# A change to a kernel

A Trainium2 kernel in raw Bass. Each change is traced through the code before it is run; then its result is given, and at the end why.

## The inputs

From the reference program:

~~~python
kernel_name = 'mk_xattn_ffn_d2_seqx_r4_b95a49'
~~~

The reference program's inputs, by name, type and shape:

~~~text
x: float32 [4, 512, 512]
ctx_512: float32 [4, 512, 128]
mask_SxS2_bk1: bool [512, 512]
mask_BxS2_bf0: bool [4, 512]
L0_xattn_Wq: float32 [128, 128]
L0_xattn_bq: float32 [128]
L0_xattn_Wk: float32 [128, 128]
L0_xattn_bk: float32 [128]
L0_ffn_w_gate: float32 [1408, 512]
L0_ffn_w_up: float32 [1408, 512]
L0_ffn_w_down: float32 [512, 1408]
L0_ffn_up_reorder_index: int32 [512]
L0_ffn_down_reorder_index: int32 [1408]
L1_xattn_Wq: float32 [2048, 512]
L1_xattn_w_kc_q: float32 [16, 128, 384]
L1_xattn_w_kc_kv: float32 [16, 128, 128]
L1_xattn_W_qr: float32 [16, 384, 64]
L1_xattn_W_kr: float32 [16, 128, 64]
L1_xattn_Wo: float32 [512, 2048]
L1_ffn_Wr: float32 [32, 512]
L1_ffn_U: float32 [32, 512, 16]
L1_ffn_V: float32 [32, 16, 512]
L1_ffn_attr: float32 [32, 32]
L1_ffn_Wa: float32 [1, 32]
~~~

## The kernel

This version passes the check below. Parts that the changes do not touch are left out, as marked.

~~~python
from contextlib import ExitStack
import numpy as np
import concourse.bass as bass
from concourse import mybir
P = 128
B, S, D = 4, 512, 512
T = B * S
NT = T // P
TPB = S // P
KC = D // P
DC = 128
FF = 1408
# ... lines 13 to 26 left out
    def sb(name, shape, dt=F32):
        return ctx.enter_context(nc.sbuf_tensor(name, shape, dt))
    def ps(name, shape, dt=F32):
        return ctx.enter_context(nc.psum_tensor(name, shape, dt))
    def sem(name):
        return ctx.enter_context(nc.semaphore(name))
# ... lines 33 to 39 left out
def after(eng, sem, value):
    if not isinstance(value, int) or value > 0:
        eng.wait_ge(sem, value)
# ... lines 43 to 46 left out
def stage_masked_attention(nc, sem, d, x_res, mean, rstd, ident, w_in):
    with ExitStack() as ctx:
        sb, ps, _ = ring(ctx, nc)
# ... lines 50 to 73 left out
        w_loaded = sem("a_w_loaded")
# ... lines 75 to 80 left out
        k_mm = sem("a_k_mm")
        k_ready = sem("a_k_ready")
        q_mm = sem("a_q_mm")
# ... lines 84 to 102 left out
        def _(sp):
            sp.dma_start(wT[:, 0, :], d["L0_WqT"]).then_inc(w_loaded, 16)
            sp.dma_start(wT[:, 1, :], d["L0_WkT"]).then_inc(w_loaded, 16)
            sp.dma_start(bias_qk[:, 0:1], d["L0_xattn_bq"].rearrange("(p o) -> p o", o=1)).then_inc(w_loaded, 16)
            sp.dma_start(bias_qk[:, 1:2], d["L0_xattn_bk"].rearrange("(p o) -> p o", o=1)).then_inc(w_loaded, 16)
            sp.dma_start(ctxT[:], d["ctxT"]).then_inc(w_loaded, 16)
# ... lines 109 to 117 left out
        def _(pool):
            pool.memset(ident[:], 0.0).then_inc(id_zero, 1)
# ... lines 120 to 134 left out
            for n in range(TPB, NT):
                pool.wait_ge(z_done, n - TPB + 1)
                pool.tensor_tensor(both_bias[:, n % TPB, :], mask_bias[:, n % TPB, :], pad_bias[:, n // TPB, :], ALU.add).then_inc(both_made, 1)
                for _ in range(2):
                    if gathers:
                        row, w, c = gathers.pop(0)
                        pool.indirect_dma_start(w_in["raw"][:, row, :], None, d[w],
                                                bass.IndirectOffsetOnAxis(ap=w_in["idx"][:, c:c + 1], axis=0)).then_inc(w_in["gathered"], 16)
        @block.tensor
        def _(pe):
            def queries(b):
                after(pe, q_ready, b)
                cols = ctxT[:, b * S:(b + 1) * S] if isinstance(b, int) else ctxT[:, bass.ds(b * S, S)]
                pe.matmul(ps_q[:], wT[:, 0, :], cols, start=True, stop=True).then_inc(q_mm, 1)
# ... lines 149 to 159 left out
            pe.wait_ge(w_loaded, 80)
            queries(0)
            for b in range(B):
                after(pe, k_ready, b - 1)
                pe.matmul(ps_k[:, b % 2, :], wT[:, 1, :], ctxT[:, b * S:(b + 1) * S], start=True, stop=True).then_inc(k_mm, 1)
# ... lines 165 to 169 left out
        def _(act):
            def keep_queries(b):
                act.wait_ge(q_mm, b + 1)
# ... lines 173 to 179 left out
            act.wait_ge(w_loaded, 80)
            keep_queries(0)
            for b in range(B):
                act.wait_ge(k_mm, b + 1)
                act.activation(kT[:, b, :], ps_k[:, b % 2, :], ACT.Identity, bias=bias_qk[:, 1:2]).then_inc(k_ready, 1)
            act.wait_ge(m_loaded, 32)
            act.activation(mask_bias[:], mask8[:], ACT.Copy, scale=MASKED).then_inc(bias_made, 1)
            act.activation(pad_bias[:], pad8[:], ACT.Copy, scale=MASKED).then_inc(bias_made, 1)
# ... lines 188 to 197 left out
        def _(dve):
# ... lines 199 to 216 left out
            def tile(n, t, b):
                s = t % 2
                after(dve, z_scaled, n - 1)
                dve.tensor_scalar(xn[:, s, :], tile_or(x_res, n), column(mean, n), column(rstd, n),
                                  ALU.subtract, ALU.mult).then_inc(xn_done, 1)
# ... lines 222 to 245 left out
def stage_quantize(nc, sem, d, x_res, mean, rstd, w_guT, w_dT, scale_rows, ident_b, qT, out_scale, w_in):
    N = 2 * FC
    with ExitStack() as ctx:
        sb, ps, _ = ring(ctx, nc)
        raw, raw_d, gathered, down_loaded = w_in["raw"], w_in["raw_d"], w_in["gathered"], w_in["down_loaded"]
# ... lines 251 to 342 left out
        def _(act):
            def scale_chunk(kind, c, slot):
# ... lines 345 to 351 left out
                act.activation(v[:, columns(kind, slot)], src, ACT.Copy, scale=by).then_inc(scaled, 1)
# ... lines 353 to 364 left out
            def centre(n):
                act.wait_ge(scaled, n + 1)
                act.activation(tile_or(raw, n), tile_or(x_res, n), ACT.Identity, bias=column(neg_mean, n)).then_inc(centred, 1)
# ... lines 368 to 370 left out
            act.activation(scaleT[:], ps_st[:, :P], ACT.Copy).then_inc(scaleT_done, 1)
# ... lines 372 to 403 left out
        def _(dve):
# ... lines 405 to 416 left out
            dve.tensor_reduce(top[:, :N], raw[:], AX_X, ALU.max, apply_absolute_value=True).then_inc(maxima, 1)
# ... lines 418 to 428 left out
            def round_chunk(kind, c, slot):
# ... lines 430 to 432 left out
                dve.tensor_tensor(q[:, cols], v[:, cols], e[:, cols], ALU.subtract).then_inc(rounded, 1)
            for kind in (WEIGHTS, TOKENS, DOWN):
                if kind is TOKENS:
                    for h in range(2):
                        tiles = slice(h * NT // 2, (h + 1) * NT // 2)
                        dve.wait_ge(centred, (h + 1) * NT // 2)
                        dve.tensor_reduce(tok_top[:, tiles], raw[:, tiles, :], AX_X, ALU.max, apply_absolute_value=True).then_inc(maxima, 1)
# ... lines 440 to 453 left out
def stage_quantized_gated(nc, sem, d, x_res, w_guT, w_dT, scale_rows, ident_b, qT, out_scale, x_out, load_next):
    with ExitStack() as ctx:
        sb, ps, _ = ring(ctx, nc)
# ... lines 457 to 519 left out
        def _(act):
            def step(n, s):
# ... lines 522 to 524 left out
                if runs(n, -2):
                    after(act, down_mm, n - 3)
                    for g, (a, b) in enumerate(TURNS):
                        act.wait_ge(hturned, 2 * (n - 2) + g + 1)
                        act.activation(hqT[:, s, a:b, :], ps_t[:, :(b - a) * P].rearrange("p (c n) -> p c n", n=P), ACT.Copy).then_inc(hqT_done, 1)
                if runs(n, 0):
                    act.wait_ge(htops, 4 * n + 3)
                    act.activation(gate[:, s, :], gate[:, s, :], ACT.Copy, scale=htop[:, s, 2:3]).then_inc(hscaled, 1)
# ... lines 533 to 574 left out
        def _(dve):
# ... lines 576 to 581 left out
            def step(n, s):
# ... lines 583 to 603 left out
                if runs(n, -1):
                    dve.wait_ge(hshifted, n)
                    after(dve, hturned, 2 * (n - 2))
                    dve.tensor_tensor(hq[:, 1 - s, :], gate[:, 1 - s, :], he[:, 1 - s, :], ALU.subtract).then_inc(hrounded, 1)
            steps(dve, step)
            dve.wait_ge(x_done, NT)
def weight_buffers(sb, sem):
    return {
        "idx": sb("w_idx", [P, FC], I32),
        "raw": sb("w_raw", [P, 2 * FC, D]),
# ... lines 614 to 618 left out
H = 16
HP = H // 2
R = 64
CQ = 384
QC = CQ // P
NP_ = B * HP
HALF = R
def scratch(nc, name, shape):
    return nc.dram_tensor(name, shape, F32).ap()
def one(a, n):
    names = "bcdefg"[:len(a.shape) - 1]
    spaced = " ".join(names)
    return a[bass.ds(n, 1)].rearrange(f"a {spaced} -> (a {names[0]}) {spaced[2:]}") if not isinstance(n, int) else a[n]
HEAD_WEIGHTS = (("cqT", QC * P), ("wqr", QC * R), ("wq", D), ("wkv", DC), ("woT", D))
HEAD_WIDTH = sum(width for _, width in HEAD_WEIGHTS)
def head_buffers(sb, sem):
    return {
# ... lines 636 to 645 stand in the diff
    sp.dma_start(h_in["w"][:, par].rearrange("p h n -> p (h n)"), one(d["head_weights"], i)).then_inc(h_in["w_loaded"][par], 16)
def load_heads(sp, d, h_in):
# ... lines 648 to 668 stand in the diff
        mv = sb("p_mv", [P, NT, 2])
        var_eps = sb("p_vareps", [P, NT])
        m_half = sb("p_mhalf", [P, NT])
        ps_m = ps("p_psm", [P, 2, 512])
        ps_a = ps("p_psa", [P, KC, 2, R])
# ... lines 674 to 678 left out
        kv_lo = sem("p_kv_lo")
        kv_turned = sem("p_kv_turned")
        kvT_hi = sem("p_kvT_hi")
# ... lines 682 to 695 stand in the diff
        b_lo = sem("p_b_lo")
        halves = sem("p_halves")
        stats_done = sem("p_stats_done")
# ... lines 699 to 704 left out
        def steps(eng, step):
            for i in range(B):
                step(i, i % 2)
            with eng.Fori(B // 2, HP // 2) as k:
                step(2 * k, 0)
                step(2 * k + 1, 1)
        def weights(par, h, name, chunks=None):
# ... lines 712 to 716 left out
            a = h_in["w"][:, par, h, start:start + width]
            return a if chunks is None else a.rearrange("p (c n) -> p c n", c=chunks)
        block = ctx.enter_context(nc.Block())
        @block.sync
        def _(sp):
            xT_dram = scr["xT"].rearrange("b p (c a t n) -> b t p c a n", c=KC, a=2, t=TPB)
            def step(i, par, load=True):
                if load:
# ... lines 725 to 732 stand in the diff
                    sp.dma_start(one(xT_dram, i // 2)[slot].rearrange("p c a n -> p (c a) n"),
                                 xT[:, slot].rearrange("p c a n -> p (c a) n").bitcast(F32)).then_inc(xT_stored[slot], 16)
            for i in range(B):
                step(i, i % 2)
            with sp.Fori(B // 2, HP // 2 - 1) as k:
                step(2 * k, 0)
                step(2 * k + 1, 1)
            for i in range(HP - 2, HP):
# ... lines 741 to 747 stand in the diff
        @block.gpsimd
        def _(pool):
            pool.memset(m_half[:], -0.5).then_inc(halves, 1)
            pool.wait_ge(kv_loaded, 48)
            for b in range(B):
                rows = kv[:, TPB * b:TPB * (b + 1), :]
                if b:
                    pool.wait_ge(rope_done, 4 * b)
                pool.tensor_tensor(rot[:, :, :DC // 2], rows[:, :, DC // 2:], sin[:, :, :DC // 2], ALU.mult).then_inc(rope_done, 1)
                pool.tensor_tensor(rot[:, :, DC // 2:], rows[:, :, :DC // 2], sin[:, :, DC // 2:], ALU.mult).then_inc(rope_done, 1)
                pool.wait_ge(rope_done, 4 * b + 2)
                pool.tensor_tensor(rows, rows, cos[:], ALU.mult).then_inc(rope_done, 1)
# ... lines 760 to 764 left out
                    pool.tensor_tensor(rstd[:], var_eps[:], m_half[:], ALU.pow).then_inc(rstd_done, 1)
            for b in range(B):
                pool.wait_ge(kv_lo, b + 1)
# ... lines 768 to 775 stand in the diff
                pe.wait_ge(w_loaded[par], 16 * (i // 2 + 1))
                for h in range(2):
                    after(pe, mid_done, 2 * i - 1 + h)
                    for c in range(QC):
                        ins = pe.matmul(ps_m[:, h, :R], weights(par, h, "cqT", QC)[:, c, :], weights(par, h, "wqr", QC)[:, c, :], start=(c == 0), stop=(c == QC - 1))
                    ins.then_inc(mid_mm, 1)
                for h in range(2):
# ... lines 783 to 789 stand in the diff
                ins.then_inc(a_mm, 1)
                for t in range(2):
                    pe.wait_ge(normed, 2 * i + t + 1)
                    after(pe, x_lo, 2 * i + t - 1)
                    for c in range(KC):
                        ins = pe.transpose(ps_t[:, t, c * P:(c + 1) * P], xn[:, t, c * P:(c + 1) * P], ident[:])
                    ins.then_inc(x_turned, 1)
                if isinstance(i, int):
                    pe.wait_ge(rope_done, 4 * i + 4)
                    after(pe, kvT_lo, i)
                    for t in range(TPB):
                        ins = pe.transpose(ps_k[:, t * P:(t + 1) * P], kv[:, TPB * i + t, :], ident[:])
                    ins.then_inc(kv_turned, 1)
# ... lines 803 to 811 stand in the diff
                    act.wait_ge(mid_mm, 2 * i + h + 1)
                    act.activation(mid[:, h, :], ps_m[:, h, :R], ACT.Copy).then_inc(mid_done, 1)
                for h in range(2):
                    act.wait_ge(b_mm, 2 * i + h + 1)
# ... lines 816 to 822 stand in the diff
                    after(act, xT_stored[slot], 16 * (i // 2))
                    act.activation(xT[:, slot, :, 0, :], ps_t[:, t, :].rearrange("p (c n) -> p c n", n=P), ACT.Copy).then_inc(x_hi, 1)
                if isinstance(i, int):
                    after(act, kv_stored, 16 * i)
                    act.wait_ge(rope_done, 4 * i + 4)
                    act.activation(kvs[:, 0], kv[:, TPB * i:TPB * (i + 1), :], ACT.Copy).then_inc(kv_hi, 1)
                    act.wait_ge(kv_turned, i + 1)
                    after(act, kvT_stored, 16 * i)
                    act.activation(kvTs[:, 0, :], ps_k[:], ACT.Copy).then_inc(kvT_hi, 1)
            steps(act, step)
        @block.vector
        def _(dve):
            for n in range(NT):
                dve.bn_stats(stats[:, n, :], x_res[:, n, :]).then_inc(stats_done, 1)
            for n in range(NT):
                dve.wait_ge(stats_done, n + 1)
                dve.bn_aggr(mv[:, n, :], stats[:, n, :]).then_inc(stats_done, 1)
# ... lines 840 to 849 stand in the diff
                    dve.tensor_tensor(tile_or(out_w[:, :, 1, :], 2 * i + h), ps_b[:, h, :],
                                      tile_or(out_w[:, :, 0, :], 2 * i + h).bitcast(F32), ALU.subtract).then_inc(b_lo, 1)
                if isinstance(i, int) and i == 0:
                    dve.wait_ge(rstd_done, 1)
                    dve.wait_ge(stats_done, 2 * NT + 2)
                for t in range(2):
# ... lines 856 to 863 stand in the diff
                    dve.tensor_tensor(xT[:, slot, :, 1, :], ps_t[:, t, :].rearrange("p (c n) -> p c n", n=P),
                                      xT[:, slot, :, 0, :].bitcast(F32), ALU.subtract).then_inc(x_lo, 1)
                if isinstance(i, int):
                    dve.wait_ge(kv_hi, i + 1)
                    dve.tensor_tensor(kvs[:, 1], kv[:, TPB * i:TPB * (i + 1), :], kvs[:, 0].bitcast(F32), ALU.subtract).then_inc(kv_lo, 1)
# ... lines 869 to 882 stand in the diff
        q_st = sb("l_qst", [P, 2, 2, S], F32R)
        k_st = sb("l_kst", [P, 2, 2, 2, S], F32R)
        prob = sb("l_prob", [P, 4, S])
# ... lines 886 to 891 left out
        ps_s = ps("l_pss", [P, 2, S])
        ps_p = ps("l_psp", [P, 2, S])
        ps_qk = ps("l_psqk", [P, S])
# ... lines 895 to 900 stand in the diff
        acc_loaded = [sem(f"l_acc_loaded{t}") for t in range(TPB)]
        acc_stored = [sem(f"l_acc_stored{t}") for t in range(TPB)]
        q_mm = sem("l_q_mm")
        k_mm = sem("l_k_mm")
# ... lines 905 to 919 left out
        def flat(a):
            letters = "bcdefg"[:len(a.shape) - 1]
            return a.rearrange(f"p {' '.join(letters)} -> p ({' '.join(letters)})").bitcast(F32)
        def iterations(eng, unit, tail):
            for j in range(UNITS):
                unit(0, j)
            with eng.Fori(1, ITERS - 1) as n:
                for j in range(UNITS):
                    unit(n, j)
            for j in range(UNITS):
                unit(ITERS - 1, j)
            for j in range(UNITS, UNITS + tail):
                unit(ITERS - 1, j)
        def lagged(n, j, lag):
            at = j - lag
            if isinstance(n, int) and n == 0 and at < 0:
                return None
            if at >= UNITS:
                return None
            return at
        def next_pair(n, j):
# ... lines 941 to 946 stand in the diff
                return None
            quad, i = at // 16, at % 16
            if isinstance(n, int) and n == ITERS - 1 and quad > 1:
                return None
            return quad, i // 4, i % 4
        block = ctx.enter_context(nc.Block())
# ... lines 953 to 960 stand in the diff
            def load_keys(b):
                sp.dma_start(flat(kvT), one(scr["kvT"], b)).then_inc(kvT_loaded, 16)
            x2 = scr["x2"].rearrange("(b t p) c -> b t p c", b=B, p=P)
            x3 = x_out.rearrange("(b t p) c -> b t p c", b=B, p=P)
# ... lines 965 to 968 left out
            sp.dma_start(flat(kv), scr["kv"][0]).then_inc(kv_loaded, 16)
            for t in range(TPB):
                sp.dma_start(acc[:, t, :], x2[0, t]).then_inc(acc_loaded[t], 16)
            def batch(b, first=False, last=False):
                if not first:
                    sp.wait_ge(c_mm, H * b)
                    sp.dma_start(flat(kv), one(scr["kv"], b)).then_inc(kv_loaded, 16)
                for p in range(HP):
                    if p == HP - 1 and not last:
# ... lines 978 to 984 stand in the diff
                    if not first and p in (1, 2):
                        for t in (2 * p - 2, 2 * p - 1):
                            swap(b, t)
            def swap(b, t):
                sp.wait_ge(added, (4 * b - 1) * TPB + t + 1)
                sp.dma_start(one(x3, b - 1)[t], acc[:, t, :]).then_inc(acc_stored[t], 16)
                sp.wait_ge(acc_stored[t], 16 * b)
                sp.dma_start(acc[:, t, :], one(x2, b)[t]).then_inc(acc_loaded[t], 16)
# ... lines 993 to 996 left out
            for t in range(TPB):
                sp.wait_ge(added, (4 * B - 1) * TPB + t + 1)
                sp.dma_start(x3[B - 1, t], acc[:, t, :]).then_inc(acc_stored[t], 16)
# ... lines 1000 to 1002 left out
        def _(pool):
            def unit(n, j):
                if j < UNITS:
                    pool.wait_ge(rinv_done, UNITS * n + j + 1)
                    pool.tensor_tensor(prob[:, j % 4, :], prob[:, j % 4, :], rinv[:, j % 4:j % 4 + 1].broadcast_to([P, S]), ALU.mult).then_inc(normed, 1)
            iterations(pool, unit, 0)
        @block.tensor
        def _(pe):
# ... lines 1011 to 1027 stand in the diff
                if j < UNITS:
                    pair, h, t = j // 8, j // 4 % 2, j % 4
                    if t == 0:
# ... lines 1031 to 1036 left out
                if (at := lagged(n, j, TURN_LAG)) is not None:
                    pe.wait_ge(normed, u - TURN_LAG + 1)
                    after(pe, pT_lo, u - TURN_LAG - 1)
                    for c in range(TPB):
                        ins = pe.transpose(ps_p[:, at % 2, c * P:(c + 1) * P], prob[:, at % 4, c * P:(c + 1) * P], ident[:])
                    ins.then_inc(turned, 1)
                if (at := lagged(n, j, PV_LAG)) is not None:
# ... lines 1044 to 1046 left out
                    if c == 0:
                        pe.wait_ge(pT_lo, 4 * g + 4)
                        after(pe, c_lo, g - 1)
                        pe.wait_ge(kv_loaded, 16 * (g // H + 1))
# ... lines 1051 to 1085 left out
        def _(act):
            def keep_queries(p, slot):
                act.wait_ge(q_mm, p + 1)
                after(act, s_mm, 8 * (p - 1))
                for h in range(2):
                    rows = slice(h * R, (h + 1) * R)
                    act.activation(q_st[rows, slot, h, :], ps_qk[rows, :], ACT.Copy).then_inc(st_hi, 1)
            def keep_keys(p, slot, h):
                act.wait_ge(k_mm, 2 * p + h + 1)
                act.activation(k_st[:, slot, h, 0, :], ps_qk[:], ACT.Copy).then_inc(st_hi, 1)
            def prepare(p, slot, i):
                if i == 4:
# ... lines 1098 to 1103 stand in the diff
                    act.wait_ge(turned, u - TURN_LAG + 1)
                    g = HEADS * n + at // 4
                    if at % 4 == 0:
                        after(act, c_mm, g - 1)
                    act.activation(pT[:, (at // 4) % 2, 0, :, (at % 4) * P:(at % 4 + 1) * P],
                                   ps_p[:, at % 2, :].rearrange("p (c n) -> p c n", n=P), ACT.Copy).then_inc(pT_hi, 1)
                if j < UNITS:
# ... lines 1111 to 1114 left out
                if j % 4 == 2 and (at := lagged(n, j, PV_LAG + 4)) is not None:
                    g = HEADS * n + at // 4
                    act.wait_ge(c_mm, g + 1)
                    after(act, out_mm, TPB * (UNITS // 16 * n + at // 16))
                    act.activation(cT[:, (at // 4) % HEADS, 0, :], ps_c[:, (at // 4) % 2, :], ACT.Copy).then_inc(c_hi, 1)
                if j % 8 == 0 and j < UNITS:
# ... lines 1121 to 1128 stand in the diff
            def keep_queries(p, slot):
                for h in range(2):
                    rows, other = slice(h * R, (h + 1) * R), slice((1 - h) * R, (2 - h) * R)
                    dve.wait_ge(st_hi, 4 * p + h + 1)
                    dve.tensor_tensor(q_st[other, slot, h, :], ps_qk[rows, :], q_st[rows, slot, h, :].bitcast(F32), ALU.subtract).then_inc(st_lo, 1)
            def keep_keys(p, slot, h):
                dve.wait_ge(st_hi, 4 * p + 3 + h)
                dve.tensor_tensor(k_st[:, slot, h, 1, :], ps_qk[:], k_st[:, slot, h, 0, :].bitcast(F32), ALU.subtract).then_inc(st_lo, 1)
            def prepare(p, slot, i):
                if i == 4:
# ... lines 1139 to 1144 stand in the diff
            def unit(n, j):
                u = UNITS * n + j
                if (at := lagged(n, j, 1)) is not None:
                    invert(n, at)
                if j < UNITS:
                    dve.wait_ge(s_mm, u + 1)
                    dve.tensor_reduce(nmax[:, j % 4:j % 4 + 1], ps_s[:, j % 2, :], AX_X, ALU.max, negate=True).then_inc(max_done, 1)
                if (at := lagged(n, j, TURN_LAG)) is not None:
                    dve.wait_ge(pT_hi, u - TURN_LAG + 1)
                    slot, cols = (at // 4) % 2, slice((at % 4) * P, (at % 4 + 1) * P)
                    dve.tensor_tensor(pT[:, slot, 1, :, cols], ps_p[:, at % 2, :].rearrange("p (c n) -> p c n", n=P),
                                      pT[:, slot, 0, :, cols].bitcast(F32), ALU.subtract).then_inc(pT_lo, 1)
                if j % 4 == 2 and (at := lagged(n, j, PV_LAG + 4)) is not None:
# ... lines 1158 to 1160 left out
                    dve.tensor_tensor(cT[:, slot, 1, :], ps_c[:, (at // 4) % 2, :], cT[:, slot, 0, :].bitcast(F32), ALU.subtract).then_inc(c_lo, 1)
                if j % 4 == 3 and (at := out_step(n, j - 1)) is not None:
                    quad, t, _ = at
                    q_index = UNITS // 16 * n + quad
                    dve.wait_ge(out_mm, TPB * q_index + t + 1 + TPB)
                    dve.wait_ge(acc_loaded[t], 16 * (q_index // (H // QUAD) + 1))
                    dve.wait_ge(added, TPB * q_index + t) if not isinstance(n, int) or n or quad or t else None
                    dve.tensor_tensor(acc[:, t, :], ps_o[:], acc[:, t, :], ALU.add).then_inc(added, 1)
                if j % 8 == 0 and j < UNITS:
# ... lines 1170 to 1178 stand in the diff
TOP = 2
def stage_routed_experts(nc, sem, d, x_in, out, ident):
    with ExitStack() as ctx:
        sb, ps, _ = ring(ctx, nc)
# ... lines 1183 to 1199 left out
        xT = sb("e_xT", [P, 2, KC, 2, P], F32R)
        sc = sb("e_sc", [P, 2, E])
        best = sb("e_best", [P, 2, 8])
        which = sb("e_which", [P, 2, 8], U32)
# ... lines 1204 to 1215 left out
        w_loaded = [sem(f"e_w_loaded{i}") for i in range(3)]
# ... lines 1217 to 1221 left out
        w_hi = sem("e_w_hi")
        w_lo = sem("e_w_lo")
# ... lines 1224 to 1255 left out
        def _(sp):
# ... lines 1257 to 1259 left out
            sp.dma_start(raw_r[:], d["WrT"].rearrange("(c p) n -> p c n", p=P)).then_inc(w_loaded[0], 16)
            load_x(0)
            sp.dma_start(raw_u[:], d["U"].rearrange("(c p) n -> p c n", p=P)).then_inc(w_loaded[1], 16)
            sp.dma_start(attr[:], d["attr"].rearrange("(o e) a -> o e a", o=1).broadcast_to([P, E, 32])).then_inc(a_loaded, 16)
            sp.dma_start(wa[:], d["Wa"].broadcast_to([P, 32])).then_inc(a_loaded, 16)
            sp.dma_start(raw_v[:], d["V"].rearrange("(c p) n -> p c n", p=P)).then_inc(w_loaded[2], 16)
            for b in range(1, B):
                load_x(b)
            def store(n, s):
                sp.wait_ge(res_done, n + 1)
                sp.dma_start(out_rows[n] if isinstance(n, int) else one(out_rows, n), res[:, s, :]).then_inc(stored[s], 16)
# ... lines 1271 to 1291 left out
        def _(act):
            def split(i, raw, w):
                act.wait_ge(w_loaded[i], 16)
                act.activation(w[:, :, 0, :], raw[:], ACT.Copy).then_inc(w_hi, 1)
            def keep_xT(n, s):
                act.wait_ge(x_turned, n + 1)
                after(act, hid_mm, n - 1)
                act.activation(xT[:, s, :, 0, :], ps_t[:, 0, :].rearrange("p (c n) -> p c n", n=P), ACT.Copy).then_inc(xT_hi, 1)
# ... lines 1300 to 1306 left out
            def step(n, s):
# ... lines 1308 to 1310 left out
                if runs(n, -1):
                    act.wait_ge(hid_turned, n)
                    after(act, v_mm, n - 2)
                    act.activation(hT[:, 1 - s, :, 0, :], ps_t[:, 1, :].rearrange("p (c n) -> p c n", n=P), ACT.Copy).then_inc(hT_hi, 1)
# ... lines 1315 to 1318 left out
        def _(pe):
# ... lines 1320 to 1327 left out
            def step(n, s):
                if runs(n, 0):
                    if isinstance(n, int) and n == 0:
                        pe.wait_ge(w_lo, 1)
# ... lines 1332 to 1337 left out
                    if isinstance(n, int) and n == 0:
                        pe.wait_ge(w_lo, 2)
# ... lines 1340 to 1352 left out
                if runs(n, -2):
                    if isinstance(n, int) and n == 2:
                        pe.wait_ge(w_lo, 3)
# ... lines 1356 to 1363 left out
        def _(dve):
            def split(i, raw, w):
                dve.wait_ge(w_hi, i + 1)
                dve.tensor_tensor(w[:, :, 1, :], raw[:], w[:, :, 0, :].bitcast(F32), ALU.subtract).then_inc(w_lo, 1)
# ... lines 1368 to 1375 left out
            def normalize(n, s):
                dve.wait_ge(rstd_done, n + 1)
                after(dve, x_turned, n)
                dve.tensor_scalar(xn[:], tile_or(x, n), mv[:, s, 0:1], rstd[:, s:s + 1], ALU.subtract, ALU.mult).then_inc(normed, 1)
            def split_xT(n, s):
                dve.wait_ge(xT_hi, n + 1)
                dve.tensor_tensor(xT[:, s, :, 1, :], ps_t[:, 0, :].rearrange("p (c n) -> p c n", n=P),
                                  xT[:, s, :, 0, :].bitcast(F32), ALU.subtract).then_inc(xT_lo, 1)
# ... lines 1384 to 1405 left out
            def step(n, s):
                routed, ahead, turning, output = runs(n, 0), runs(n, 2), runs(n, -1), runs(n, -2)
# ... lines 1408 to 1422 left out
                if routed:
                    past(dve, route, base + 3, ticks)
                    dve.max_index(which[:, s, :], best[:, s, :], sc[:, s, :]).then_inc(route, 1)
                if ahead:
                    add_eps(n + 2, s)
                if routed:
                    dve.wait_ge(route, base + 4)
                    dve.tensor_copy(whichf[:, s, :], which[:, s, :TOP]).then_inc(route, 1)
# ... lines 1431 to 1440 left out
                if turning:
                    dve.wait_ge(hT_hi, n)
                    dve.tensor_tensor(hT[:, 1 - s, :, 1, :], ps_t[:, 1, :].rearrange("p (c n) -> p c n", n=P),
                                      hT[:, 1 - s, :, 0, :].bitcast(F32), ALU.subtract).then_inc(hT_lo, 1)
# ... lines 1445 to 1476 left out
def latent_tables():
    step = np.float32(1.0) / np.float32(10000.0) ** (np.arange(0, DC, 2, dtype=np.float32) / np.float32(DC))
    angle = np.arange(S, dtype=np.float32)[:, None] * step[None, :]
    sin, cos = np.repeat(np.sin(angle), 2, axis=-1), np.repeat(np.cos(angle), 2, axis=-1)
    sin[:, :DC // 2] *= -1
    return cos, sin
def stage(nc, build, *args):
    with ExitStack() as ctx:
        used = []
        def sem(name):
            used.append(ctx.enter_context(nc.semaphore(name)))
            return used[-1]
        build(nc, sem, *args)
        with nc.Block() as block:
            @block.sync
            def _(sp):
                for s in used:
                    sp.sem_clear(s)
def program(nc, d, out):
    with ExitStack() as ctx:
        sb, _, _ = ring(ctx, nc)
        ident = sb("ident", [P, P])
        scr = {
            "x2": scratch(nc, "s_x2", [T, D]),
# ... lines 1501 to 1508 stand in the diff
            with ExitStack() as first:
                sb1, _, sem1 = ring(first, nc)
# ... lines 1511 to 1513 left out
                with ExitStack() as gated:
                    def far(name, shape, dt=F32):
                        return gated.enter_context(nc.sbuf_tensor(name, shape, dt, side="right"))
                    with ExitStack() as loads:
                        sb_in, _, sem_in = ring(loads, nc)
                        w_in = weight_buffers(sb_in, sem_in)
                        stage(nc, stage_masked_attention, d, x_res, mean, rstd, ident, w_in)
# ... lines 1521 to 1526 left out
                        stage(nc, stage_quantize, d, x_res, mean, rstd, w_guT, w_dT, scale_rows, ident_b, qT, out_scale, w_in)
                    h_in = head_buffers(sb1, sem1)
                    stage(nc, stage_quantized_gated, d, x_res, w_guT, w_dT, scale_rows, ident_b, qT, out_scale,
# ... lines 1530 to 1536 stand in the diff
        return a.reshape(H, QC, P, -1).transpose(0, 2, 1, 3).reshape(H, P, -1)
    parts = {
        "cqT": rows_by_chunks(np.asarray(inputs["L1_xattn_w_kc_q"]).transpose(0, 2, 1)),
        "wqr": rows_by_chunks(np.asarray(inputs["L1_xattn_W_qr"])),
        "wq": np.asarray(inputs["L1_xattn_Wq"]).reshape(H, P, D),
        "wkv": np.asarray(inputs["L1_xattn_w_kc_kv"]),
        "woT": np.asarray(inputs["L1_xattn_Wo"]).T.reshape(H, P, D),
# ... lines 1544 to 1549 stand in the diff
    def laid(a, *axes):
        a = np.asarray(a)
        return np.ascontiguousarray(a.transpose(axes) if axes else a)
    cos, sin = latent_tables()
    flat_ctx = laid(inputs["ctx_512"]).reshape(T, DC)
    arrays = {
        "x": laid(inputs["x"]).reshape(T, D),
        "ctx": flat_ctx,
        "ctxT": laid(flat_ctx, 1, 0),
        "attn_mask": laid(inputs["mask_SxS2_bk1"]),
        "pad_mask": laid(inputs["mask_BxS2_bf0"]),
        "L0_WqT": laid(inputs["L0_xattn_Wq"], 1, 0),
        "L0_WkT": laid(inputs["L0_xattn_Wk"], 1, 0),
        "L0_xattn_bq": laid(inputs["L0_xattn_bq"]),
        "L0_xattn_bk": laid(inputs["L0_xattn_bk"]),
        "L0_ffn_w_gate": laid(inputs["L0_ffn_w_gate"]),
        "L0_ffn_w_up": laid(inputs["L0_ffn_w_up"]),
        "L0_ffn_w_down": laid(inputs["L0_ffn_w_down"]),
# ... lines 1568 to 1574 stand in the diff
        "WrT": laid(inputs["L1_ffn_Wr"], 1, 0),
        "attr": laid(inputs["L1_ffn_attr"]),
        "Wa": laid(inputs["L1_ffn_Wa"]),
# ... lines 1578 to 1583 left out
    return r.results[0]["out_x"].reshape(B, S, D)
~~~

## The check

Each version is built for the chip and then run in the instruction-level simulator with its race detector on. The run must end, and the outputs must be finite and agree with the reference within bounds. A version can fail by a data race, a semaphore race, a deadlock, NaN or inf, wrong values, a read of memory that it has not written, or a refusal by the build. The simulator fills memory that was never written with NaN and refuses most reads of bytes that still belong to an earlier tile.

## Change 1, to the kernel above

~~~diff
--- before.py
+++ after.py
@@ -636,10 +636,8 @@
         "kv": sb("p_kv", [P, NT, DC]),
         "cos": sb("p_cos", [P, TPB, DC]),
         "sin": sb("p_sin", [P, TPB, DC]),
-        "wkr": sb("p_wkr", [P, H, 2, R]),
         "w": sb("p_w", [P, 2, 2, HEAD_WIDTH]),
         "kv_loaded": sem("p_kv_loaded"),
-        "kr_loaded": sem("p_kr_loaded"),
         "w_loaded": [sem(f"p_w_loaded{s}") for s in range(2)],
     }
 def load_pair(sp, d, h_in, i, par):
@@ -648,21 +646,18 @@
     sp.dma_start(h_in["kv"][:], d["ctx"].rearrange("(n p) c -> p n c", p=P)).then_inc(h_in["kv_loaded"], 16)
     sp.dma_start(h_in["cos"][:], d["rope_cos"].rearrange("(n p) c -> p n c", p=P)).then_inc(h_in["kv_loaded"], 16)
     sp.dma_start(h_in["sin"][:], d["rope_sin"].rearrange("(n p) c -> p n c", p=P)).then_inc(h_in["kv_loaded"], 16)
-    for j in range(2):
-        sp.dma_start(h_in["wkr"][:, :, j, :], d["W_krT"].rearrange("c (h r) -> c h r", r=R)).then_inc(h_in["kr_loaded"], 16)
     for i in range(2):
         load_pair(sp, d, h_in, i, i)
 def stage_prepare_heads(nc, sem, d, scr, x_res, mean, rstd, ident, out_w, h_in):
     with ExitStack() as ctx:
         sb, ps, _ = ring(ctx, nc)
-        kv, cos, sin, wkr = h_in["kv"], h_in["cos"], h_in["sin"], h_in["wkr"]
-        kv_loaded, kr_loaded, w_loaded = h_in["kv_loaded"], h_in["kr_loaded"], h_in["w_loaded"]
+        kv, cos, sin = h_in["kv"], h_in["cos"], h_in["sin"]
+        kv_loaded, w_loaded = h_in["kv_loaded"], h_in["w_loaded"]
         rot = sb("p_rot", [P, TPB, DC])
         kvs = sb("p_kvs", [P, 2, TPB, DC], F32R)
         kvTs = sb("p_kvTs", [P, 2, S], F32R)
-        wkrs = sb("p_wkrs", [P, HP, 2, 2, P], F32R)
         mid = sb("p_mid", [P, 2, R])
-        a_hl = sb("p_a", [P, KC, 2, P], F32R)
+        a_sb = sb("p_a", [P, KC, P])
         xn = sb("p_xn", [P, 2, D])
         xT = sb("p_xT", [P, 4, KC, 2, P], F32R)
         stats = sb("p_stats", [P, NT, 6])
@@ -682,14 +677,10 @@
         kvT_lo = sem("p_kvT_lo")
         kv_stored = sem("p_kv_stored")
         kvT_stored = sem("p_kvT_stored")
-        kr_hi = sem("p_kr_hi")
-        kr_lo = sem("p_kr_lo")
-        kr_stored = sem("p_kr_stored")
         mid_mm = sem("p_mid_mm")
         mid_done = sem("p_mid_done")
         a_mm = sem("p_a_mm")
-        a_hi = sem("p_a_hi")
-        a_lo = sem("p_a_lo")
+        a_kept = sem("p_a_kept")
         a_stored = sem("p_a_stored")
         b_mm = sem("p_b_mm")
         b_hi = sem("p_b_hi")
@@ -725,8 +716,8 @@
                     sp.wait_ge(a_mm, i + 1)
                     sp.wait_ge(b_mm, 2 * i + 2)
                     load_pair(sp, d, h_in, i + 2, par)
-                sp.wait_ge(a_lo, i + 1)
-                sp.dma_start(one(scr["a"], i), a_hl[:].rearrange("p c a n -> p (c a n)").bitcast(F32)).then_inc(a_stored, 16)
+                sp.wait_ge(a_kept, i + 1)
+                sp.dma_start(one(scr["a"], i), a_sb[:].rearrange("p c n -> p (c n)")).then_inc(a_stored, 16)
                 for t in range(2):
                     sp.wait_ge(x_lo, 2 * i + t + 1)
                     slot = 2 * par + t
@@ -741,7 +732,6 @@
                 step(i, i % 2, load=False)
             sp.wait_ge(kv_stored, 16 * B)
             sp.wait_ge(kvT_stored, 16 * B)
-            sp.wait_ge(kr_stored, 16)
             sp.wait_ge(a_stored, 16 * HP)
             for s in range(4):
                 sp.wait_ge(xT_stored[s], 16 * (NT // 4))
@@ -768,8 +758,6 @@
                 pool.dma_start(scr["kv"][b], kvs[:].rearrange("p a t c -> p (a t c)").bitcast(F32)).then_inc(kv_stored, 16)
                 pool.wait_ge(kvT_lo, b + 1)
                 pool.dma_start(scr["kvT"][b], kvTs[:].rearrange("p a l -> p (a l)").bitcast(F32)).then_inc(kvT_stored, 16)
-            pool.wait_ge(kr_lo, 2)
-            pool.dma_start(scr["kr"].rearrange("g p n -> p g n"), wkrs[:].rearrange("p g h a n -> p g (h a n)").bitcast(F32)).then_inc(kr_stored, 16)
         @block.tensor
         def _(pe):
             def step(i, par):
@@ -783,7 +771,7 @@
                     after(pe, b_lo, 2 * i - 1 + h)
                     pe.matmul(ps_b[:, h, :], weights(par, h, "wkv"), weights(par, h, "woT"), start=True, stop=True).then_inc(b_mm, 1)
                 pe.wait_ge(mid_done, 2 * i + 2)
-                after(pe, a_lo, i)
+                after(pe, a_kept, i)
                 for h in range(2):
                     for c in range(KC):
                         ins = pe.matmul(ps_a[:, c, h, :], weights(par, h, "wq")[:, c * P:(c + 1) * P], mid[:, h, :], start=True, stop=True)
@@ -803,9 +791,6 @@
             steps(pe, step)
         @block.scalar
         def _(act):
-            act.wait_ge(kr_loaded, 32)
-            for h in range(2):
-                act.activation(wkrs[:, :, h, 0, :], wkr[:].rearrange("p (g h) j r -> p h g (j r)", h=2)[:, h], ACT.Copy).then_inc(kr_hi, 1)
             def step(i, par):
                 after(act, a_mm, i)
                 for h in range(2):
@@ -816,7 +801,7 @@
                     act.activation(tile_or(out_w[:, :, 0, :], 2 * i + h), ps_b[:, h, :], ACT.Copy).then_inc(b_hi, 1)
                 act.wait_ge(a_mm, i + 1)
                 after(act, a_stored, 16 * i)
-                act.activation(a_hl[:, :, 0, :], ps_a[:].rearrange("p c s r -> p c (s r)"), ACT.Copy).then_inc(a_hi, 1)
+                act.activation(a_sb[:], ps_a[:].rearrange("p c s r -> p c (s r)"), ACT.Copy).then_inc(a_kept, 1)
                 for t in range(2):
                     slot = 2 * par + t
                     act.wait_ge(x_turned, 2 * i + t + 1)
@@ -840,10 +825,6 @@
             dve.wait_ge(stats_done, 2 * NT)
             dve.tensor_scalar(var_eps[:], mv[:, :, 1], LN_EPS, None, ALU.add).then_inc(stats_done, 1)
             dve.tensor_copy(mean[:], mv[:, :, 0]).then_inc(stats_done, 1)
-            for h in range(2):
-                dve.wait_ge(kr_hi, h + 1)
-                dve.tensor_tensor(wkrs[:, :, h, 1, :], wkr[:].rearrange("p (g h) j r -> p h g (j r)", h=2)[:, h],
-                                  wkrs[:, :, h, 0, :].bitcast(F32), ALU.subtract).then_inc(kr_lo, 1)
             def step(i, par):
                 for h in range(2):
                     dve.wait_ge(b_hi, 2 * i + h + 1)
@@ -856,8 +837,6 @@
                     n = 2 * i + t
                     after(dve, x_turned, n - 1)
                     dve.tensor_scalar(xn[:, t, :], tile_or(x_res, n), column(mean, n), column(rstd, n), ALU.subtract, ALU.mult).then_inc(normed, 1)
-                dve.wait_ge(a_hi, i + 1)
-                dve.tensor_tensor(a_hl[:, :, 1, :], ps_a[:].rearrange("p c s r -> p c (s r)"), a_hl[:, :, 0, :].bitcast(F32), ALU.subtract).then_inc(a_lo, 1)
                 for t in range(2):
                     slot = 2 * par + t
                     dve.wait_ge(x_hi, 2 * i + t + 1)
@@ -869,14 +848,16 @@
                     dve.wait_ge(kvT_hi, i + 1)
                     dve.tensor_tensor(kvTs[:, 1, :], ps_k[:], kvTs[:, 0, :].bitcast(F32), ALU.subtract).then_inc(kvT_lo, 1)
             steps(dve, step)
-def stage_latent_attention(nc, sem, scr, x_out, ident, out_w):
+def stage_latent_attention(nc, sem, d, scr, x_out, ident, out_w):
     UNITS, HEADS, ITERS = 32, 8, B * H // 8
     TURN_LAG, PV_LAG, OUT_LAG = 2, 6, 23
     QUAD = 4
     with ExitStack() as ctx:
         sb, ps, _ = ring(ctx, nc)
-        a_w = sb("l_aw", [P, 2, KC, 2, P], F32R)
-        kr_w = sb("l_krw", [P, 2, 2, 2, P], F32R)
+        a_raw = sb("l_araw", [P, 2, KC, P])
+        kr_raw = sb("l_krraw", [P, 2, 2, P])
+        a_w = sb("l_aw", [P, 2, KC, P], F32R)
+        kr_w = sb("l_krw", [P, 2, 2, P], F32R)
         xT = sb("l_xT", [P, KC, 2, S], F32R)
         kvT = sb("l_kvT", [P, 2, S], F32R)
         kv = sb("l_kv", [P, 2, TPB, DC], F32R)
@@ -895,6 +876,8 @@
         ps_c = ps("l_psc", [P, 2, S])
         ps_o = ps("l_pso", [P, D])
         w_loaded = [sem(f"l_w_loaded{s}") for s in range(2)]
+        w_hi = sem("l_w_hi")
+        w_lo = sem("l_w_lo")
         xT_loaded = [sem(f"l_xT_loaded{c}") for c in range(KC)]
         kvT_loaded = sem("l_kvT_loaded")
         kv_loaded = sem("l_kv_loaded")
@@ -941,6 +924,11 @@
             if j >= UNITS or (isinstance(n, int) and n == ITERS - 1 and j >= UNITS - 8):
                 return None
             return n * 4 + j // 8 + 1, (j // 8 + 1) % 2
+        def to_split(n, j):
+            which, ahead = {7: (0, 2), 1: (1, 1)}.get(j % 8, (None, 0))
+            if which is None or j >= UNITS or (isinstance(n, int) and n == ITERS - 1 and j // 8 + ahead >= UNITS // 8):
+                return None
+            return which, n * 4 + j // 8 + ahead, (j // 8 + ahead) % 2
         def out_step(n, j):
             at = j - OUT_LAG
             if isinstance(n, int) and n == 0 and at < 0:
@@ -953,8 +941,8 @@
         @block.sync
         def _(sp):
             def load_pair(p, slot, h):
-                sp.dma_start(flat(a_w[:, slot]), one(scr["a"], h)).then_inc(w_loaded[slot], 16)
-                sp.dma_start(flat(kr_w[:, slot]), one(scr["kr"], h)).then_inc(w_loaded[slot], 16)
+                sp.dma_start(flat(a_raw[:, slot]), one(scr["a"], h)).then_inc(w_loaded[slot], 16)
+                sp.dma_start(flat(kr_raw[:, slot]), one(d["kr_pairs"], h)).then_inc(w_loaded[slot], 16)
             def load_tokens(b):
                 for c in range(KC):
                     sp.dma_start(flat(xT[:, c]), one(scr["xT"], b)[:, c * 2 * S:(c + 1) * 2 * S]).then_inc(xT_loaded[c], 16)
@@ -978,7 +966,7 @@
                         sp.wait_ge(q_mm, HP * (b + 1))
                         load_tokens(b + 1)
                     if not (last and p >= HP - 2):
-                        sp.wait_ge(k_mm, 2 * (HP * b + p + 1))
+                        sp.wait_ge(w_lo, 2 * (HP * b + p + 1))
                         load_pair(None, p % 2, (p + 2) % HP)
                     if p == HP - 1 and not last:
                         load_keys(b + 1)
@@ -1011,17 +999,18 @@
             def queries(p, slot, c):
                 if c == 0:
                     after(pe, st_lo, 4 * p)
-                    pe.wait_ge(w_loaded[slot], 32 * (p // 2 + 1))
+                    pe.wait_ge(w_lo, 2 * p + 1)
                 pe.wait_ge(xT_loaded[c], 16 * (p // HP + 1))
                 for m, (x, y) in enumerate(((0, 0), (0, 1), (1, 0))):
-                    ins = pe.matmul(ps_qk[:], a_w[:, slot, c, x, :], xT[:, c, y, :], start=(c == 0 and m == 0), stop=(c == KC - 1 and m == 2))
+                    ins = pe.matmul(ps_qk[:], a_w[:, x, c, :], xT[:, c, y, :], start=(c == 0 and m == 0), stop=(c == KC - 1 and m == 2))
                 if c == KC - 1:
                     ins.then_inc(q_mm, 1)
             def keys(p, slot, h):
                 pe.wait_ge(st_lo, 4 * p + 2 + h)
+                pe.wait_ge(w_lo, 2 * p + 2)
                 pe.wait_ge(kvT_loaded, 16 * (p // HP + 1))
                 for m, (x, y) in enumerate(((0, 0), (0, 1), (1, 0))):
-                    ins = pe.matmul(ps_qk[:], kr_w[:, slot, h, x, :], kvT[:, y, :], start=(m == 0), stop=(m == 2))
+                    ins = pe.matmul(ps_qk[:], kr_w[:, x, h, :], kvT[:, y, :], start=(m == 0), stop=(m == 2))
                 ins.then_inc(k_mm, 1)
             def unit(n, j):
                 u = UNITS * n + j
@@ -1098,6 +1087,14 @@
                     keep_queries(p, slot)
                 if i == 6:
                     keep_keys(p, slot, 0)
+            def split_weights(which, p, slot):
+                act.wait_ge(w_loaded[slot], 32 * (p // 2 + 1))
+                if which == 0:
+                    after(act, q_mm, p)
+                    act.activation(a_w[:, 0], a_raw[:, slot], ACT.Copy).then_inc(w_hi, 1)
+                else:
+                    after(act, k_mm, 2 * p)
+                    act.activation(kr_w[:, 0], kr_raw[:, slot], ACT.Copy).then_inc(w_hi, 1)
             def unit(n, j):
                 u = UNITS * n + j
                 if (at := lagged(n, j, TURN_LAG)) is not None:
@@ -1121,8 +1118,13 @@
                     keep_keys(4 * n + j // 8, (j // 8) % 2, 1)
                 if (np := next_pair(n, j)) is not None:
                     prepare(np[0], np[1], j % 8)
+                if (np := to_split(n, j)) is not None:
+                    split_weights(*np)
+            split_weights(0, 0, 0)
+            split_weights(1, 0, 0)
             for i in range(8):
                 prepare(0, 0, i)
+            split_weights(0, 1, 1)
             iterations(act, unit, PV_LAG + 5)
         @block.vector
         def _(dve):
@@ -1139,6 +1141,10 @@
                     keep_queries(p, slot)
                 if i == 6:
                     keep_keys(p, slot, 0)
+            def split_weights(which, p, slot):
+                w, raw = ((a_w, a_raw), (kr_w, kr_raw))[which]
+                dve.wait_ge(w_hi, 2 * p + 1 + which)
+                dve.tensor_tensor(w[:, 1], raw[:, slot], w[:, 0].bitcast(F32), ALU.subtract).then_inc(w_lo, 1)
             def invert(n, j):
                 dve.wait_ge(exp_done, UNITS * n + j + 1)
                 dve.reciprocal(rinv[:, j % 4:j % 4 + 1], rsum[:, j % 4:j % 4 + 1]).then_inc(rinv_done, 1)
@@ -1170,9 +1176,14 @@
                     keep_keys(4 * n + j // 8, (j // 8) % 2, 1)
                 if (np := next_pair(n, j)) is not None:
                     prepare(np[0], np[1], j % 8)
+                if (np := to_split(n, j)) is not None:
+                    split_weights(*np)
             dve.sem_inc(out_mm, TPB)
+            split_weights(0, 0, 0)
+            split_weights(1, 0, 0)
             for i in range(8):
                 prepare(0, 0, i)
+            split_weights(0, 1, 1)
             iterations(dve, unit, OUT_LAG + 1)
 E = 32
 RE = 16
@@ -1501,8 +1512,7 @@
             "x3": scratch(nc, "s_x3", [T, D]),
             "kv": scratch(nc, "s_kv", [B, P, 2 * TPB * DC]),
             "kvT": scratch(nc, "s_kvT", [B, P, 2 * S]),
-            "kr": scratch(nc, "s_kr", [HP, P, 4 * P]),
-            "a": scratch(nc, "s_a", [HP, P, 2 * KC * P]),
+            "a": scratch(nc, "s_a", [HP, P, KC * P]),
             "xT": scratch(nc, "s_xT", [B, P, 2 * KC * S]),
         }
         with ExitStack() as heads:
@@ -1530,7 +1540,7 @@
                           scr["x2"], lambda sp: load_heads(sp, d, h_in))
                 out_w = heads.enter_context(nc.sbuf_tensor("out_w", [P, H, 2, D], F32R, side="right"))
                 stage(nc, stage_prepare_heads, d, scr, x_res, mean, rstd, ident, out_w, h_in)
-            stage(nc, stage_latent_attention, scr, scr["x3"], ident, out_w)
+            stage(nc, stage_latent_attention, d, scr, scr["x3"], ident, out_w)
         stage(nc, stage_routed_experts, d, scr["x3"], out, ident)
 def head_weights(inputs):
     def rows_by_chunks(a):
@@ -1544,6 +1554,10 @@
     }
     by_head = np.concatenate([parts[name] for name, _ in HEAD_WEIGHTS], axis=2)
     return np.ascontiguousarray(by_head.reshape(HP, 2, P, HEAD_WIDTH).transpose(0, 2, 1, 3).reshape(HP, P, 2 * HEAD_WIDTH))
+def key_weights(inputs):
+    a = np.asarray(inputs["L1_xattn_W_kr"]).transpose(1, 0, 2)
+    twice = np.stack([a, a], axis=2).reshape(DC, HP, 2 * P)
+    return np.ascontiguousarray(twice.transpose(1, 0, 2))
 def kernel(**inputs):
     import concourse.bacc as bacc
     from concourse.bass_utils import run_bass_kernel_spmd
@@ -1568,7 +1582,7 @@
         "down_idx": laid(inputs["L0_ffn_down_reorder_index"]),
         "rope_cos": cos,
         "rope_sin": sin,
-        "W_krT": laid(inputs["L1_xattn_W_kr"], 1, 0, 2).reshape(DC, H * R),
+        "kr_pairs": key_weights(inputs),
         "head_weights": head_weights(inputs),
         "U": laid(inputs["L1_ffn_U"], 1, 0, 2).reshape(D, E * RE),
         "V": laid(inputs["L1_ffn_V"]).reshape(E * RE, D),
~~~

### Trace

1. Hunks in order.
- `head_buffers`/`load_heads`: drop `wkr`, `kr_loaded` and two loads.
- `stage_prepare_heads`: drops `wkrs`, `kr_hi/lo/stored`; `a_hl` becomes plain F32 `a_sb` [P, KC, P]; `a_hi`/`a_lo` become `a_kept`.
- sync, gpsimd, tensor, scalar and vector queues there: the matching waits and splits change or go.
- `stage_latent_attention`: new `a_raw`, `kr_raw` (two slots). `a_w`, `kr_w` become single-buffered hi/lo pairs. New `w_hi`, `w_lo` and `to_split`.
- sync queue there: `load_pair` fills the raw buffers; the wait before it moves from `k_mm` to `w_lo`.
- PE: `queries` and `keys` wait on `w_lo`. ACT and DVE gain `split_weights`.
- `program`/`kernel`: scratch "kr" goes, "a" halves, and `key_weights` lays out `kr_pairs`.

2. Are any waits lost in the prepare stage? ACT writes `a_sb` after `act.wait_ge(a_mm, i + 1)` and `after(act, a_stored, 16 * i)`. SP stores it after `sp.wait_ge(a_kept, i + 1)`. PE rewrites `ps_a` only after `after(pe, a_kept, i)`. For i = 0, 1, 7 the counts are 1, 2, 8 with one increment per trip. DVE no longer reads `ps_a`, so ACT's completion alone frees the bank. The removed `kr_stored` wait has no remaining producer. This part is ordered.

3. Does the host layout match? `a` is (DC, H, R) = (128, 16, 64); stacked it is (128, 16, 2, 64), reshaped to (128, 8, 256), transposed to (8, 128, 256). One row of pair g is h, j, r, the same order as the old `(g h) j r -> p h g (j r)`. `kr_raw[:, slot]` is [128, 2, 128], flattened to 256. The sizes agree. `a` is 512 per partition on both the store and the load.

4. SBUF in the latent stage: `a_w` shrinks from 8 to 4 KiB and `a_raw` adds 4. `kr_w` shrinks from 4 to 2 KiB and `kr_raw` adds 2. There is no net growth.

5. Do the split counts line up? ACT and DVE issue a0, k0, a1 in the prologue. During pair 0's units come k1 at j = 1 and a2 at j = 7; then k2 at j = 9 and a3 at j = 15. So a_p is increment 2p+1 and k_p is 2p+2, matching `dve.wait_ge(w_hi, 2 * p + 1 + which)` and PE's `w_lo` values. In the last iteration `to_split` gives k29 (j = 1), a30 (j = 7), k30 (j = 9), a31 (j = 15), k31 (j = 17), then None. The total is 64 for 32 pairs, which fits.

6. Is the single-buffered `a_w` overwritten too early? ACT's `after(act, q_mm, p)` holds a_p until queries 0..p-1 have completed. DVE's low half follows through `w_hi`. For a2, `q_mm` must reach 2, which `keep_queries(1)` at j = 4 has already awaited. DVE's earlier read of `a_w[:, 0]` precedes the `w_lo` that PE waited for. `kr_w` is held likewise by `after(act, k_mm, 2 * p)`. Both close.

7. Is the raw slot reused safely? Before loading pair P+2, SP runs `sp.wait_ge(w_lo, 2 * (HP * b + p + 1))`, meaning a_P and k_P are both split. DVE's completion follows ACT's read through `w_hi`. The slot is free, so for `a_raw` and `kr_raw` the new wait is right.

8. Can SP and ACT wait on each other? a_{8b+2} is split at unit 7 of batch b and needs the p = 0 load, behind `c_mm` = 16b. The last unit of the preceding batch reaches PV at unit 5. The p = 1 swaps need `added` from DVE units 11 and 15; they precede the p = 2 load, which feeds unit 23. The p = 2 swaps need units 19 and 23, where the add precedes the split in DVE order; the p = 3 load feeds unit 31. No cycle appears in the printed lines.

9. What else did the removed `k_mm` wait protect? The next lines of the same loop body are `if p == HP - 1 and not last:` and `load_keys(b + 1)`. `load_keys` is only `sp.dma_start(flat(kvT), one(scr["kvT"], b)).then_inc(kvT_loaded, 16)`, with no wait. `kvT` has one slot, [P, 2, S]. In the old code, at b = 0, p = 7, SP had passed `k_mm` >= 16, so all sixteen key matmul groups of batch 0 had finished reading `kvT`.

10. Now run b = 0, p = 7 in the new code. SP waits `q_mm` >= 8, issues `load_tokens(1)`, waits `w_lo` >= 16, issues the pair load, then `load_keys(1)`. Increment 16 of `w_lo` is k7, split at j = 1 of pair 6's units. It depends on `k_mm` >= 14, the keys of pairs 0 to 6 only. `q_mm` = 8 is the end of pair 7's queries.

11. Could `keys(7, 0)` and `keys(7, 1)` still be ordered before that DMA? They need `pe.wait_ge(st_lo, 4 * p + 2 + h)`, i.e. 30 and 31. `st_lo` = 30 follows `keep_queries(7)` on ACT and DVE, which itself waits for `q_mm` = 8. So both key groups necessarily come after `q_mm` = 8, and after `w_lo` = 16 through `pe.wait_ge(w_lo, 2 * p + 2)`. Those are exactly the events that release SP. ACT and DVE keep h = 0 only at i == 6, and `st_lo` = 31 follows that, so the h = 1 group is some units later still.

12. Does PE's own wait help? `pe.wait_ge(kvT_loaded, 16 * (p // HP + 1))` for p = 7 asks for 16, met since batch 0's load. The second load raises it to 32 and the wait still passes. Nothing makes the DMA wait for the reads: SP's next wait on PE work is `c_mm` in `batch(1)`, issued after `load_keys(1)`. The Trainium skill states that DMA engines do not wait on semaphores themselves; the waiting happens on the issuing sequencer, so SP's waits are all there is.

13. `load_tokens` keeps its own `q_mm` wait, so `xT` remains ordered. The `kvT` gap recurs at every batch boundary.

14. Weighing: layout, counts, slot reuse and progress hold. The unordered DMA write of `kvT` against PE's reads for pair 7 exists on every schedule. Wrong scores could follow for the last pair of heads, but the race detector would meet the conflicting access first. A data race on `kvT` at the first batch change is the forecast.

Verdict before the run: it fails with a data race (chance of passing: 4 in 100).

### Result

The version failed with a data race.

~~~text
RaceCondition: Single-core race (core 0)
READ(l_kvT) without proper synchronization with prior op WRITE(l_kvT) that updates l_kvT_loaded to 32, but this READ only waited on l_kvT_loaded >= 16. The prior op is SDMA packets on HWDGE queue of SP (qSPDynamicHW) engines 0,1,2,3,4,5,6,7,8,9,10,11,12,13,14,15 (#88 on engine 0).
Prior Instruction I-3711 :  SP DMACopy out=[dt.float32@l_kvT_set:[[1024, 128], [1, 1024]]] in=[dt.float32@s_kvT_set+131072:[[1024, 128], [1, 1024]]] queue=qSPDynamicHW mode=Copy oob_is_err=True cce_op=AluOpType.bypass single_packet=False ant_dge_precooked=True  update:S[l_kvT_loaded]+=16
Current Instruction I-5512 :  PE Matmult wait:S[l_kvT_loaded]>=R[PE_tmp_5431] out=[dt.float32@l_psqk_set:[[512, 128], [1, 512]]] in=[dt.float32r@l_kvT_set:[[1024, 128], [1, 512]], dt.float32r@l_krw_set:[[512, 128], [1, 128]]] start_tensor_calc=True stop_tensor_calc=False tile_size=(128, 128) tile_position=(0, 0) 
~~~

## Trying a fix

Steps 9 to 13 found this fault. The message's WRITE of `l_kvT`, raising `l_kvT_loaded` to 32, is `load_keys(1)`; its PE READ, waiting for 16, is a batch 0 `keys` matmul. `load_keys` needs the `k_mm` count that the `w_lo` wait replaced.

~~~diff
--- before.py
+++ after.py
@@ -970,4 +970,5 @@
                         load_pair(None, p % 2, (p + 2) % HP)
                     if p == HP - 1 and not last:
+                        sp.wait_ge(k_mm, 2 * HP * (b + 1))
                         load_keys(b + 1)
                     if not first and p in (1, 2):
~~~

At b = 0 the added wait asks for `k_mm` >= 16, so both key groups of pair 7 have finished before `kvT` is rewritten; later batches need 32 and 48. The pair load stays ahead of it on `w_lo`, and the original kernel made SP wait for the same count here, so a deadlock is unlikely. The main risk is a second race in the new single-buffered weights that the first one hid. Chance of passing: 91 in 100.

The patched version passed the check.

The run confirms that the one added wait removes the reported race and that no second fault showed under the check; the patched version was not run on a chip. The patch cures the fault and keeps the rest of the change. It gives up only the early reload of `kvT`: at a batch's last pair SP again waits for that batch's key products, while the pair load still goes ahead on `w_lo`.

## Why change 1 failed

A buffer that another engine reads may be reloaded by a DMA only after a wait that its last readers are ordered before: one that counts them, or one on an event that follows them. Here `w_lo` >= 16 is the split of pair 7's key weights, which comes before pair 7's key matmuls, so it does not cover them. The rule comes from the code and the message. Before the change, the `k_mm` wait placed ahead of `load_pair` also stood ahead of `load_keys(b + 1)`, and so protected `kvT`. The Trainium skill says the issuing sequencer does a DMA's semaphore waiting, so a chip could also feed batch 1's keys to pair 7; not run.

The trace in hindsight. The forecast was right. Steps 9 to 12 decided it, and they hold.

The result settles the open question of whether anything in left-out lines, such as the SP driver around `batch`, ordered the load. Step 8's finding of no cycle rests partly on left-out PE lines; the pass of the patched version, which keeps the new `w_lo` waits and adds one on `k_mm`, supports it. The patched version also closes the gap named in step 13, since the wait is there for every non-last b.

To carry over. When a wait is removed or swapped for a weaker one, as here because the first buffer gained staging, check every later instruction on that queue that relied on the old wait, here the unguarded `load_keys` into single-buffered `kvT`.
